# A change to a kernel

A Trainium2 kernel in raw Bass. Each change is traced through the code before it is run; then its result is given, and at the end why.

## The inputs

From the reference program:

~~~python
kernel_name = 'mk_macaron_d1_jaxref_r8_ac37a9'
_drawn_inputs = setup_inputs
def setup_inputs(seed: int=0):
    np.random.seed(seed)
    _w = jnp.asarray
    def _L0_attn_setup():
        import jax, jax.numpy as jnp
        import numpy as np
        D_MODEL = 128
        NUM_HEADS = 16
        D_K = D_MODEL // NUM_HEADS
        BATCH, SEQ = (2, 256)
        key = jax.random.key(seed)
        k = jax.random.split(key, 5)
        std = np.sqrt(2.0 / (D_MODEL + D_MODEL)).astype(np.float32)
        return {'x': jax.random.normal(k[0], (BATCH, SEQ, D_MODEL), dtype=jnp.float32), 'WQ': jax.random.normal(k[1], (D_MODEL, D_MODEL), dtype=jnp.float32) * std, 'WK': jax.random.normal(k[2], (D_MODEL, D_MODEL), dtype=jnp.float32) * std, 'WV': jax.random.normal(k[3], (D_MODEL, D_MODEL), dtype=jnp.float32) * std, 'WO': jax.random.normal(k[4], (D_MODEL, D_MODEL), dtype=jnp.float32) * std}
    _L0_attn_in = _L0_attn_setup()
    def _L0_ffn_setup():
        import jax, jax.numpy as jnp
        import numpy as np
        B, T, D, H, E, TOPK = (2, 256, 128, 256, 8, 2)
        key = jax.random.key(seed)
        ks = jax.random.split(key, 5)
        s_in = 1.0 / np.sqrt(D)
        s_hid = 1.0 / np.sqrt(H)
        return {'x': jax.random.normal(ks[0], (B, T, D), dtype=jnp.float32), 'gate_w': jax.random.normal(ks[1], (E, D), dtype=jnp.float32) * s_in, 'w1': jax.random.normal(ks[2], (E, H, D), dtype=jnp.float32) * s_in, 'w2': jax.random.normal(ks[3], (E, D, H), dtype=jnp.float32) * s_hid, 'w3': jax.random.normal(ks[4], (E, H, D), dtype=jnp.float32) * s_in}
    _L0_ffn_in = _L0_ffn_setup()
    _d = {'L0_attn_x': _L0_attn_in['x'], 'L0_attn_WQ': _L0_attn_in['WQ'], 'L0_attn_WK': _L0_attn_in['WK'], 'L0_attn_WV': _L0_attn_in['WV'], 'L0_attn_WO': _L0_attn_in['WO'], 'L0_ffn_gate_w': _L0_ffn_in['gate_w'], 'L0_ffn_w1': _L0_ffn_in['w1'], 'L0_ffn_w2': _L0_ffn_in['w2'], 'L0_ffn_w3': _L0_ffn_in['w3']}
    _x0 = _d['L0_attn_x']
    _d['L0_attn_x'] = jax.random.normal(jax.random.fold_in(jax.random.key(seed), 1), (16, 256, 128), dtype=_x0.dtype)
    del _x0
    return _d
def setup_inputs(seed=0):
    import zlib
    import numpy as np
    out = dict(_drawn_inputs(seed))
    spreads = {}
    factors = {}
    for name, (base, spread) in spreads.items():
        noise = np.random.default_rng([zlib.crc32(name.encode()), seed]).standard_normal(out[name].shape)
        drawn = base * np.exp(spread * noise) if base else spread * noise
        out[name] = jnp.asarray(drawn.astype(out[name].dtype))
    for name, factor in factors.items():
        out[name] = (out[name] * factor).astype(out[name].dtype)
    return out
~~~

## The kernel

This version passes the check below. Parts that the changes do not touch are left out, as marked.

~~~python
from contextlib import ExitStack
import numpy as np
import concourse.bass as bass
from concourse import mybir
F32 = mybir.dt.float32
F16 = mybir.dt.float16
BF16 = mybir.dt.bfloat16
I32 = mybir.dt.int32
ALU = mybir.AluOpType
ACT = mybir.ActivationFunctionType
AX = mybir.AxisListType
P = 128
D = 128
SEQ = 256
HEADS, DK = 16, 8
E, HID = 8, 256
TILES = 4
GTOK = TILES * P
CHUNKS = E * HID // P
LAG = 3
HG = 4
PAIRS = 8
HALF = 64
WSCALE = 256.0
EPS = 1e-5
NEG = -1.0e30
MLIMIT = 60000.0
SM_SCALE = DK ** -0.5
# ... lines 29 to 38 stand in the diff
NTMAX = max(NT)
RTMAX = max(RT)
ETILES = RTMAX * P // SLOTS
Y_TILE = tuple(sum(NT[:s]) for s in range(SETS))
Y_SECOND = Y_TILE[SECOND]
Y_DENSE = (0, E * BLOCKS[0])
U_TILE = tuple(y + E * BLOCKS[0] for y in Y_TILE)
U_SECOND = U_TILE[SECOND]
# ... lines 47 to 52 left out
D_Y = 2
D_IO = 4
D_YG = 4
D_XT = 6
# ... lines 57 to 63 left out
def done(n, depth=0):
    return n + 1 + depth
def build_macaron(nc, x_in, w_up1, w_up3, w_down, w_small, out, batches):
    groups = batches * SEQ // GTOK
    assert groups == GROUPS and batches == 2 * GROUPS
    rows = [n * SLOTS for n in NT]
    sorted_x = [nc.dram_tensor(f"sorted_x{k}", (rows[k], 2 * D), F16, kind="Internal").ap() for k in range(SETS)]
    qk_rows = [nc.dram_tensor(f"qk_rows{k}", (P, 4, GTOK), F16, kind="Internal").ap() for k in range(2)]
    sorted_y = [nc.dram_tensor(f"sorted_y{k}", (rows[k], D), F32, kind="Internal").ap() for k in range(SETS)]
    ctx = ExitStack()
    with ctx:
        def sb(name, shape, dt):
            return ctx.enter_context(nc.sbuf_tensor(name, shape, dt))
        def sem(name):
            return ctx.enter_context(nc.semaphore(name))
        X = sb("X", [P, groups * TILES * D], F32)
# ... lines 80 to 101 left out
        before = sb("before", [P, E, E], F32)
        tile_no = sb("tile_no", [P, NTMAX, E - 1], F32)
        stats = sb("stats", [P, TILES, 6], F32)
        meanvar = sb("meanvar", [P, TILES, 2], F32)
        var_eps = sb("var_eps", [P, TILES], F32)
        minus_half = sb("minus_half", [P, TILES], F32)
        rstd = sb("rstd", [P, TILES], F32)
        xn = sb("xn", [P, TILES, D], F32)
# ... lines 110 to 112 left out
        r_meanvar = sb("r_meanvar", [P, GROUPS, TILES, 2], F32)
        r_var_eps = sb("r_var_eps", [P, GROUPS, TILES], F32)
        r_rstd = sb("r_rstd", [P, GROUPS, TILES], F32)
        r_shift = sb("r_shift", [P, GROUPS, TILES], F32)
        r_xn = sb("r_xn", [P, 2, TILES, D], F32)
# ... lines 118 to 141 left out
        zc = sb("zc", [P, 2, 2, PAIRS, GTOK], F16)
# ... lines 143 to 151 left out
        on = sb("on", [P, 2, D], F32)
# ... lines 153 to 192 left out
        consts = sem("consts")
# ... lines 194 to 196 left out
        rstd_done = sem("rstd_done")
        xn_done = sem("xn_done")
# ... lines 199 to 206 left out
        y_added = sem("y_added")
# ... lines 208 to 219 left out
        r_mean = sem("r_mean")
        r_eps_added = sem("r_eps_added")
        r_rstd_done = sem("r_rstd_done")
# ... lines 223 to 228 stand in the diff
        gate_step = sem("gate_step")
        gate_diff = sem("gate_diff")
# ... lines 231 to 254 left out
        qk_stored = [sem("q_stored"), sem("k_stored")]
        zc_done = [sem("zc_done0"), sem("zc_done1")]
        vaug_set = sem("vaug_set")
        zc_set = sem("zc_set")
        out_done = sem("out_done")
        held = sem("held")
        def hold(eng, what, value):
            eng.wait_ge(what, value)
            eng.sem_inc(held, 1)
# ... lines 264 to 268 left out
        CONSTS = 22
# ... lines 270 to 277 left out
        def m0_use(g, which=0):
            if g < 2 or g == 2 and which < 3:
                return M0_ATT + 4 * g + which
            if g == groups - 1:
                return M0_ATT + (37, 38, 39, 42)[which]
            return M0_ATT + 6 * g - 6 + which + (2 if which == 3 else 0)
# ... lines 284 to 288 left out
        def x_place(s, i):
            k = Y_TILE[s] + i - (Y_SECOND if s >= SECOND else 0)
            ring, first = (xt_second, D_XT) if s >= SECOND else (xt_first, 0)
# ... lines 292 to 298 left out
        EARLY = 2 * TILES
# ... lines 300 to 322 left out
            return 4 * b - 1
        def max_use(b):
# ... lines 325 to 330 stand in the diff
            g = b // 2 - 2
            return g if b % 2 == 0 and 0 <= g < LATE else None
# ... lines 333 to 336 left out
        def _(sp):
            xv = x_in.rearrange("(t p) d -> p t d", p=P)
            Xv = X[:, :].rearrange("p (t d) -> p t d", d=D)
            for g in range(groups):
                sp.dma_start(Xv[:, g * TILES:(g + 1) * TILES, :], xv[:, g * TILES:(g + 1) * TILES, :])\
                    .then_inc(x_loaded[g], 16)
                if g == 0:
                    sp.dma_start(wsmall_f[:, :], w_small).then_inc(small_loaded, 16)
            def fill(k):
                sp.dma_start(sorted_x[k].rearrange("(t p) d -> p t d", p=P),
                             zeros[:, :].unsqueeze(1).broadcast_to([P, rows[k] // P, 2 * D])).then_inc(zeroed[k], 16)
            sp.wait_ge(consts, 1)
# ... lines 349 to 354 left out
            def blank_values():
                row_of = value_row[:, :, :].rearrange("p a b -> p (a b)")
                sp.dma_start(vaug[:, :, :, :, :].rearrange("p a b c d -> p (a b c d)").rearrange("p (n c) -> p n c", c=2 * D),
                             row_of.unsqueeze(1).broadcast_to([P, 16, 2 * D])).then_inc(vaug_set, 16)
            def blank_keys():
                sp.wait_ge(w_lo, 13)
                for par in range(2):
                    for side, what in ((0, zeros), (1, ones_h)):
                        sp.dma_start(zc[:, par, side].rearrange("p a b -> p (a b)").rearrange("p (n c) -> p n c", c=2 * D),
                                     what[:, :].unsqueeze(1).broadcast_to([P, 16, 2 * D])).then_inc(zc_set, 16)
            sp.wait_ge(consts, 18)
            blank_values()
            blank_keys()
            def load(s, i):
                x, loaded, _ = x_place(s, i)
                if tile_before(s, i) is not None:
                    sp.wait_ge(h3_ready, done(tile_before(s, i)))
                sp.dma_start_transpose(x, sorted_x[s][i * SLOTS:(i + 1) * SLOTS, :]).then_inc(loaded, 16)
            def store(s, i):
                y, _ = y_place(s, i)
                sp.wait_ge(y_copied, done(Y_TILE[s] + i, D_Y))
                sp.dma_start(sorted_y[s][i * SLOTS:(i + 1) * SLOTS, :].rearrange("(u p) d -> p u d", p=P), yb[:, y])\
                    .then_inc(y_stored[y], 16)
            def keep_products(g, par, which):
# ... lines 379 to 385 stand in the diff
                hold(sp, qk_stored[side], 16 * (g + 1))
                if not isinstance(g, int) or g > 1:
                    hold(sp, st_ready, done(PAIRS * (2 * g - 3) + 4 * half + 3))
                src = qk_rows[par].rearrange("(h i) c t -> i c h t", i=2 * DK)
                pairs = slice(4 * half, 4 * half + 4)
# ... lines 391 to 396 stand in the diff
                for a in range(2):
                    r = HALF * (a + 1) - 1
                    sp.dma_start(zc[r:r + 1, (q // 2) % 2, 0, :, e * SEQ:(e + 1) * SEQ],
# ... lines 400 to 417 left out
            def experts(tiles, beside=None, first_loads=lambda s, i: -D_XT):
                for k in range(-D_XT, len(tiles)):
                    for j, (s, i) in enumerate(tiles):
                        if max(j - D_XT, first_loads(s, i)) == k:
                            if i == 0:
                                sp.wait_ge(scattered[s], 16 * 2 * RT[s])
                            load(s, i)
                    if k >= LAG:
                        store(*tiles[k - LAG])
                    if beside:
                        beside(k)
# ... lines 429 to 452 stand in the diff
                    fill(b // 2 - 2)
            experts([(s, i) for s in (2, 3) for i in range(NT[s])])
            ov = out.rearrange("(t p) d -> p t d", p=P)
            def finished(t, n):
                sp.dma_start(ov[:, t:t + n, :], Xv[:, t:t + n, :]).then_inc(out_done, 16)
            def dense_finished(m):
                sp.wait_ge(y_added, done(Y_DENSE[1] + E * m + E - 1, D_Y))
                finished(D0[1] + 2 * m, 2)
            def routed_finished(s, t, n):
                sp.wait_ge(x_sum, 2 * (A_TILE[s] + t + n))
# ... lines 463 to 472 left out
            sp.wait_ge(out_done, 16 * 10)
        @block.gpsimd
        def _(pool):
            ps = nc.gpsimd
            ps.memset(zeros[:, :], 0.0).then_inc(consts, 1)
            ps.memset(minus_half[:, :], -0.5).then_inc(consts, 1)
            ps.memset(ident[:, :], 0.0).then_inc(consts, 1)
            pool.wait_ge(consts, 3)
            ps.affine_select(out=ident[:, :], in_=ident[:, :], compare_op=ALU.not_equal, fill=1.0, base=0,
                             pattern=[[-1, P]], channel_multiplier=1).then_inc(consts, 1)
            pool.wait_ge(consts, 4)
            ps.tensor_copy(ident_h[:, :], ident[:, :]).then_inc(consts, 1)
            ps.tensor_copy(ident_b[:, :], ident[:, :]).then_inc(consts, 1)
            def routing_constants():
                ps.iota(rank[:, :, :], pattern=[[0, ALL], [-1, E]], base=E, channel_multiplier=0,
                        allow_small_or_imprecise_dtypes=True).then_inc(consts, 1)
                ps.memset(ones_b[:, :], 1.0).then_inc(consts, 1)
                ps.memset(earlier[:, :], 1.0).then_inc(consts, 1)
                ps.memset(chosen[:, RTMAX, :], 0.0).then_inc(consts, 1)
                ps.memset(before[:, :, :], 1.0).then_inc(consts, 1)
                ps.iota(bounds[:, :, :], pattern=[[0, E], [SLOTS, ETILES]], base=0, channel_multiplier=0,
                        allow_small_or_imprecise_dtypes=True).then_inc(consts, 1)
# ... lines 495 to 514 left out
            def layer_norm(n):
                hold(pool, ln_mean, TILES * (n + 1))
                ps.tensor_scalar(var_eps[:, :], meanvar[:, :, 1], EPS, None, ALU.add).then_inc(eps_added, 1)
                pool.wait_ge(eps_added, done(n))
                ps.tensor_tensor(rstd[:, :], var_eps[:, :], minus_half[:, :], ALU.pow).then_inc(rstd_done, 1)
            def route_norm(s, g, buf):
# ... lines 521 to 527 left out
                pool.wait_ge(r_eps_added, done(n))
                ps.tensor_tensor(r_rstd[:, buf, :], r_var_eps[:, buf, :], minus_half[:, :], ALU.pow)\
                    .then_inc(r_rstd_done, 1)
                if s == 0:
                    pool.wait_ge(r_rstd_done, done(n))
# ... lines 533 to 543 left out
            def scatter(s, t, pace=None, ks=range(2)):
                if t == 0 and 0 in ks:
                    pool.wait_ge(rows_done, s + 1)
                    pool.wait_ge(xs_lo, GROUPS * (s // SECOND) + -(-(R0[s] + RT[s]) // TILES))
                    pool.wait_ge(zeroed[s], 16)
                for k in ks:
                    if pace is not None:
                        pace(2 * t + k)
                    ps.indirect_dma_start(
                        out=sorted_x[s],
                        out_offset=bass.IndirectOffsetOnAxis(ap=row[:, s, k, t:t + 1], axis=0),
                        in_=xs[:, R0[s] + t, :], in_offset=None).then_inc(scattered[s], 16)
            def gather(s, t, ks=range(2)):
# ... lines 557 to 562 left out
                for k in ks:
                    ps.indirect_dma_start(
                        out=yg[:, a % D_YG, k, :], out_offset=None, in_=sorted_y[s],
# ... lines 566 to 577 stand in the diff
                    pool.wait_ge(rstd_done, done(n))
                ps.tensor_scalar(xn[:, t, :], X[:, (TILES * n + t) * D:(TILES * n + t + 1) * D], meanvar[:, t, 0:1],
                                 rstd[:, t:t + 1], ALU.subtract, ALU.mult).then_inc(xn_done, 1)
# ... lines 581 to 590 stand in the diff
                                 negmax[:, q % 2].rearrange("p h a s -> p s (h a)")[:, 0:2, :],
                                 -MLIMIT, MLIMIT, ALU.max, ALU.min).then_inc(clamp_done, 1)
            def normalise_rows(g, buf, t):
                if t == 0:
                    pool.wait_ge(r_rstd_done, done(GROUPS + g))
                    pool.wait_ge(xs_lo, GROUPS + g)
                ps.tensor_scalar(r_xn[:, g % 2, t, :], X[:, (TILES * g + t) * D:(TILES * g + t + 1) * D],
                                 r_meanvar[:, buf, t, 0:1], r_rstd[:, buf, t:t + 1], ALU.subtract, ALU.mult)\
                    .then_inc(r_xn_done, 1)
            def step(b, q, G, scores=True, ln=True, gathers=(), route=None, scatters=(None, ())):
                first, moments = scatters
# ... lines 602 to 643 left out
            for d in range(2 * RT[3]):
                pool.wait_ge(hi_done, done(U_TILE[2] + LAG + 6 * d // 10, D_H))
# ... lines 646 to 650 left out
        def _(act):
# ... lines 652 to 654 left out
            act.sem_inc(y_copied, D_Y)
# ... lines 656 to 661 left out
            def x_high(use, par):
                act.wait_ge(m0_ready, done(use))
                s_.activation(xh[:, par, :], bank[:, B_M0, :], ACT.Copy).then_inc(m0_hi, 1)
            def normalise_first(g):
                act.wait_ge(r_scaled, g + 1)
                if g >= 2:
                    act.wait_ge(xs_lo, g - 1)
                for t in range(TILES):
                    s_.activation(r_xn[:, g % 2, t, :], X[:, (TILES * g + t) * D:(TILES * g + t + 1) * D], ACT.Identity,
# ... lines 671 to 678 stand in the diff
                    .then_inc(xs_hi, 1)
            def transposed_first(g):
                act.wait_ge(rt_ready, g + 1)
# ... lines 682 to 721 left out
            def y_weigh(p, m, e):
                n, k = U_DENSE[p] + E * m + e, Y_DENSE[p] + E * m + e
                act.wait_ge(y_ready, done(n, D_HID))
                if k >= D_YW:
                    act.wait_ge(y_added, done(k - D_YW, D_Y))
# ... lines 727 to 729 left out
            def experts(s, end, beside=None):
                for i in range(NT[s]):
                    y_copy(s, i)
                    ahead(U_TILE[s] + i + LAG, 0, end)
                    if i + LAG == NT[s] - 1 and s == 3:
                        block_copy(1, 0)
                    if beside:
                        beside(i + LAG)
# ... lines 738 to 747 left out
            def weight_high(k):
                for n, w in enumerate((w1h, w3h, w2h)):
                    act.wait_ge(w_loaded[3 * k + n], 16)
# ... lines 751 to 757 stand in the diff
                if g >= 4:
                    weight_high(g - 4)
                if g == 6:
                    tanh(0, 0, R0[1])
            transposed_first(GROUPS - 1)
            block_copy(0, 0)
# ... lines 764 to 770 stand in the diff
                act.wait_ge(m0_ready, done(m0_use(G, 1)))
                s_.activation(qksplit[:, par, 1, :], bank[:, B_M0, :], ACT.Copy, scale=1.0 / WSCALE)\
                    .then_inc(m0_hi, 1)
            def k_high(G, par):
                act.wait_ge(m0_ready, done(m0_use(G, 2)))
                s_.activation(qksplit[:, par, 2, :], bank[:, B_M0, :], ACT.Copy, scale=1.0 / WSCALE)\
                    .then_inc(m0_hi, 1)
            def v_copy(G, par):
                act.wait_ge(m0_ready, done(m0_use(G, 3)))
# ... lines 780 to 782 left out
            def o_copy(b, q, half):
                act.wait_ge(pv_done, done(4 * b + 2 * half + 1, D_PT))
# ... lines 785 to 795 left out
            def step(b, q, G, prev=True, route=None, ready=None):
                late = route is not None and route < LATE
                for u in range(PAIRS):
# ... lines 799 to 832 left out
                    if route is not None:
                        if u == (6 if late else 4):
# ... lines 835 to 858 stand in the diff
            o_copy(batches - 1, 3, 1)
            def last_group(slot):
                if slot == 3:
                    tanh(3, R0[3], RT[3])
# ... lines 863 to 876 left out
        def _(dve):
# ... lines 878 to 880 left out
            dve.sem_inc(y_added, D_Y)
# ... lines 882 to 885 left out
            def x_tile(t, n=1):
                return X[:, bass.ds(t * D, n * D)]
            def ln_stat(n, t, tile):
                v_.bn_stats(stats[:, t, :], x_tile(tile)).then_inc(ln_stats, 1)
            def ln_mean_of(n, t):
                hold(dve, ln_stats, TILES * n + t + 1)
                v_.bn_aggr(meanvar[:, t, :], stats[:, t, :]).then_inc(ln_mean, 1)
            def x_low(n_hi, use, par):
                dve.wait_ge(m0_hi, done(n_hi))
                v_.tensor_tensor(xl[:, par, :], bank[:, B_M0, :], xh[:, par, :], ALU.subtract)\
                    .then_inc(m0_freed, 1)
            def hi_use(g):
                return 3 * g
# ... lines 899 to 936 left out
            def first(src, peak, which, hot, t0, n):
# ... lines 938 to 956 left out
            def places(s):
                n = RT[s]
                dve.wait_ge(m0_ready, done(M0_SUMS[s]))
                total = bank[:, B_M0, n * E:(n + 1) * E]
                link(v_.tensor_tensor(over[:, :, :], total.unsqueeze(2).broadcast_to([P, E, ETILES]),
                                      bounds[:, :, :], ALU.is_gt))
                link(v_.tensor_reduce(ntiles[:, :], over[:, :, :], AX.X, ALU.add))
                link(v_.tensor_tensor(shares[:, :, :], ntiles[:, :].unsqueeze(1).broadcast_to([P, E, E]),
                                      before[:, :, :], ALU.mult))
                link(v_.tensor_reduce(start[:, :], shares[:, :, :], AX.X, ALU.add))
                v_.scalar_tensor_tensor(place[:, 0:n, :],
                                        start[:, :].unsqueeze(1).broadcast_to([P, n, E]), float(SLOTS),
                                        bank[:, B_M0, 0:n * E].rearrange("p (a b) -> p a b", b=E),
                                        ALU.mult, ALU.add).then_inc(m0_freed, 1)
# ... lines 971 to 977 left out
            def tile_experts(s):
                n = NT[s]
                link(v_.tensor_tensor(passed[:, 0:n, :], tile_no[:, 0:n, :],
                                      start[:, 1:E].unsqueeze(1).broadcast_to([P, n, E - 1]),
                                      ALU.is_ge))
                link(v_.tensor_reduce(expert[:, 0:n], passed[:, 0:n, :], AX.X, ALU.add))
                v_.tensor_scalar(woffset[:, s, 0:n], expert[:, 0:n], float(HID), None, ALU.mult)\
                    .then_inc(tiles_done, 1)
# ... lines 986 to 1005 left out
            def product(n):
# ... lines 1007 to 1010 left out
                v_.scalar_tensor_tensor(prod[:, n % D_H], bank[:, B_H3 + n % 2, :], 1.0 / WSCALE,
                                        silu[:, n % D_H], ALU.mult, ALU.mult).then_inc(prod_done, 1)
            def add(s, t):
                a = A_TILE[s] + t
                buf, tile = a % D_YG, R0[s] + t
                dve.wait_ge(gathered[buf], 32 * (a // D_YG + 1))
                for k in range(2):
                    v_.scalar_tensor_tensor(x_tile(tile), yg[:, buf, k, :],
                                            weight[:, s // SECOND, k, tile:tile + 1],
                                            x_tile(tile), ALU.mult, ALU.add).then_inc(x_sum, 1)
                    dve.wait_ge(x_sum, 2 * a + k + 1)
            def weighted_add(p, m, e):
                k = Y_DENSE[p] + E * m + e
                dve.wait_ge(y_weighted, 2 * (k + 1))
                if e > 0:
                    dve.wait_ge(y_added, done(k - 1, D_Y))
                tiles = x_tile(D0[p] + 2 * m, 2)
                v_.tensor_tensor(tiles, yw[:, k % D_YW, :], tiles, ALU.add).then_inc(y_added, 1)
# ... lines 1029 to 1044 left out
            def weight_low(k):
                cols = slice(k * 512, (k + 1) * 512)
                for n, (hi, lo) in enumerate(((w1h, w1l), (w3h, w3l), (w2h, w2l))):
                    dve.wait_ge(w_hi, 2 + 3 * k + n)
                    v_.scalar_tensor_tensor(lo[:, cols], wstage[:, 3 * k + n, :], WSCALE, hi[:, cols],
                                            ALU.mult, ALU.subtract).then_inc(w_lo, 1)
# ... lines 1051 to 1057 stand in the diff
                    logits_first(g - 2)
                if g == 5:
                    dve.wait_ge(rg_copied, 4)
                    dve.wait_ge(consts, 15)
                    highest(0, R0[1])
# ... lines 1063 to 1072 stand in the diff
                    weight_low(0)
                if g == 6:
                    weights(0, 0, 0, R0[1])
                    combine(0)
            weight_low(1)
            tile_experts(0)
# ... lines 1079 to 1084 left out
            product(2)
            low_part(1)
# ... lines 1087 to 1104 stand in the diff
                dve.wait_ge(m0_hi, done(3 * G + 1))
                v_.scalar_tensor_tensor(qksplit[:, par, 0, :], bank[:, B_M0, :], 1.0 / WSCALE,
                                        qksplit[:, par, 1, :], ALU.mult, ALU.subtract).then_inc(m0_freed, 1)
            def k_low(G, par):
                dve.wait_ge(m0_hi, done(3 * G + 2))
                v_.scalar_tensor_tensor(qksplit[:, par, 3, :], bank[:, B_M0, :], 1.0 / WSCALE,
                                        qksplit[:, par, 2, :], ALU.mult, ALU.subtract).then_inc(m0_freed, 1)
            def row_max(b, q, k, b0=B_S):
                dve.wait_ge(s_ready, done(PAIRS * b + k))
                v_.tensor_reduce(negmax[:, q % 2, k],
                                 bank[:, b0:b0 + 2, 0:384].rearrange("p a (s k) -> p a s k", k=P),
                                 AX.X, ALU.max, negate=True).then_inc(s_reduced, 1)
            def combine_max(b, q):
                dve.wait_ge(s_reduced, done(PAIRS * b + PAIRS - 1, D_S))
                part = negmax[:, q % 2].rearrange("p h a s -> p s (h a)")
                v_.tensor_tensor(part[:, 1, :], part[:, 1, :], part[:, 2, :], ALU.min).then_inc(m_combined, 1)
            def o_norm(b, use):
                view = bank[:, B_Y[0]:B_Y[0] + 2, :].rearrange("p b (h r) -> p b h r", r=32)
                dve.wait_ge(m1_ready, done(use))
                v_.reciprocal(rden[:, :, :], view[:, :, :, DK]).then_inc(rden_done, 1)
# ... lines 1125 to 1132 left out
            def step(b, q, G, prev=True, adds=(), route=None, ready=None, buf=None):
                odd = q % 2 == 1
                late = route is not None and route < LATE
                for k in range(PAIRS):
# ... lines 1137 to 1147 left out
                    if odd and G_ok(G + 2):
                        if k == delayed(b):
                            x_low(hi_use(G + 2), m0_use(G + 2), (q // 2) % 2)
                        if k == 2 + delayed(b):
                            q_low(G + 2, (q // 2) % 2)
                        if k == 4 + delayed(b):
# ... lines 1154 to 1160 stand in the diff
                        if k == 0:
                            if not late:
                                dve.wait_ge(m1_freed, m1_use(b))
                                row_stats(route, buf, range(TILES))
                            row_means(1, route, buf, range(2 if late else 0, TILES))
                        if route >= BY_POOL:
# ... lines 1167 to 1197 left out
                    if not odd and G_ok(G + 2):
# ... lines 1199 to 1201 left out
                        if k == (0 if prev else 1):
                            for t in range(TILES):
                                ln_mean_of(G + 2, t)
                    if odd and G_ok(G + 3) and k in (3, 5):
                        for t in range(k - 3, k - 1):
                            ln_stat(G + 3, t, TILES * (G + 3) + t)
            def paced_adds(unit):
# ... lines 1209 to 1249 stand in the diff
            o_norm(batches, M1_TAIL)
            second(R0[3], RT[3], 3)
            product(U_SECOND)
            product(U_SECOND + 1)
            low_part(U_SECOND)
            x_add(batches, M1_TAIL + 2)
            product(U_SECOND + 2)
# ... lines 1257 to 1259 left out
            def last_group(unit):
# ... lines 1261 to 1283 left out
                paced_adds(unit)
            units(U_SECOND + LAG, U_DENSE[1] + LAG, last_group)
            dense(1, paced_adds)
        @block.tensor
        def _(pe):
            t_ = nc.tensor
# ... lines 1290 to 1296 stand in the diff
                    last = t_.transpose(bank[:, B_M0, t * P:(t + 1) * P], xn[:, t, :], ident[:, :])
                last.then_inc(m0_ready, 1)
# ... lines 1299 to 1320 left out
            def transpose_first(g):
                pe.wait_ge(xs_lo, g + 1)
# ... lines 1323 to 1330 left out
            def transpose_rows(g, halves=range(2)):
# ... lines 1332 to 1334 left out
                if 1 in halves:
                    pe.wait_ge(xs_lo, GROUPS + g + 1)
# ... lines 1337 to 1433 left out
            def dense_down(p, m, e):
# ... lines 1435 to 1437 left out
                elif p == 1:
                    pe.wait_ge(y_copied, done(sum(NT) - 2 + n, D_Y))
                down(U_DENSE[p] + n, e * HID)
            def experts(s, beside=None):
                for i in range(NT[s]):
                    tile_down(s, i)
                    later = i + LAG - NT[s]
                    if later < 0:
                        tile_up(s, i + LAG, (lambda: block_parts(1, 0)) if s == 3 and later == -1 else None)
                    elif s in (0, 2):
                        tile_up(s + 1, later)
                    elif s == 3:
                        dense_up(1, 0, later)
                    if beside:
                        beside(i + LAG)
# ... lines 1453 to 1466 left out
            pe.wait_ge(consts, 6)
            pe.wait_ge(w_lo, 1)
            transpose_first(0)
            for g in range(1, GROUPS):
                if g == 5:
                    pe.wait_ge(consts, 15)
# ... lines 1473 to 1476 left out
            block_parts(0, 0)
            pe.wait_ge(rg_copied, GROUPS)
# ... lines 1479 to 1485 stand in the diff
            dense(0, first_columns)
            WQ, WK, WV, WO = (slice(k * D, (k + 1) * D) for k in range(4))
            def project(G, par, which):
                use = m0_use(G, 1 + which)
                pe.wait_ge(m0_freed, use)
                if which < 2:
                    w = (WQ, WK)[which]
                    last = split_product(bank[:, B_M0, :], wsh[:, w], wsl[:, w], xh[:, par, :], xl[:, par, :])
                else:
                    for t in range(TILES):
                        toks = slice(t * P, (t + 1) * P)
                        last = split_product(bank[:, B_M0, toks], xh[:, par, toks], xl[:, par, toks],
                                             wsh[:, WV], wsl[:, WV])
                last.then_inc(m0_ready, 1)
            def side(a):
                return slice(HALF * a, HALF * (a + 1))
# ... lines 1502 to 1508 stand in the diff
                    q0 = e * SEQ + qb * P
                    for a in range(2):
                        rows = slice(HALF * a, HALF * (a + 1) - 1)
                        for g in range(2):
                            t_.matmul(bank[side(g), b0 + a, qb * P:(qb + 1) * P + qb * P],
                                      zc[rows, par, 0, u, q0 + HALF * g:q0 + HALF * (g + 1)],
# ... lines 1515 to 1595 left out
            def step(b, q, G, prev=True, route=None, ready=None):
# ... lines 1597 to 1600 left out
                for u in range(PAIRS):
# ... lines 1602 to 1645 left out
                    if u == 7:
# ... lines 1647 to 1649 left out
                        if not odd and G_ok(G + 2) and not delayed(b + 1):
                            x_transpose(G + 2, m0_use(G + 2))
                        if b == ROUTED:
# ... lines 1653 to 1684 stand in the diff
            o_back(batches, 0, M1_TAIL, range(FRONT, HG))
            pe.wait_ge(exp_done, done(PAIRS * batches - 1, D_ST))
            tile_up(2, 0)
# ... lines 1688 to 1723 left out
~~~

## The check

Each version is built for the chip and then run in the instruction-level simulator with its race detector on. The run must end, and the outputs must be finite and agree with the reference within bounds. A version can fail by a data race, a semaphore race, a deadlock, NaN or inf, wrong values, a read of memory that it has not written, or a refusal by the build. The simulator fills memory that was never written with NaN and refuses most reads of bytes that still belong to an earlier tile.

## Change 1, to the kernel above

~~~diff
--- before.py
+++ after.py
@@ -29,10 +29,10 @@
 SLOTS = 256
 GROUPS = 8
 ALL = GROUPS * TILES
-R0 = (0, 16, 0, 16)
+R0 = (4, 16, 0, 16)
 RT = (12, 16, 16, 10)
 SETS, SECOND = 4, 2
-D0 = (12, 26)
+D0 = (0, 26)
 DT = (4, 6)
 BLOCKS = tuple(n // 2 for n in DT)
 NT = tuple((2 * n * P + E * (SLOTS - 1)) // SLOTS for n in RT)
@@ -223,6 +223,8 @@
         r_shift_made = sem("r_shift_made")
         r_scaled = sem("r_scaled")
         r_xn_first = sem("r_xn_first")
+        r_xn_late = sem("r_xn_late")
+        xn_dense = sem("xn_dense")
         r_xn_done = sem("r_xn_done")
         xs_hi = sem("xs_hi")
         xs_lo = sem("xs_lo")
@@ -325,6 +327,9 @@
             return m1_use(b) + 2
         M1_TAIL = m1_use(batches)
         LATE, BY_POOL = GROUPS - 2, 4
+        MERGED = 2
+        def zc_count(half, groups):
+            return 96 * (groups if half == 0 else max(0, groups - MERGED))
         def routed_in(b):
             return b // 2 - 1 if b % 2 and b > 1 else None
         def finished_in(b):
@@ -379,7 +384,7 @@
                 hold(sp, m0_freed, m0_use(g, 1 + which) + 1)
                 for half in range(2):
                     if not isinstance(g, int) or g > 1:
-                        hold(sp, zc_done[half], 96 * (g - 1))
+                        hold(sp, zc_done[half], zc_count(half, g - 1))
                 comps = slice(2 * which, 2 * which + 2)
                 sp.dma_start(qk_rows[par][:, comps, :], qksplit[:, par, comps]).then_inc(qk_stored[which], 16)
             def stack(g, par, half, side):
@@ -391,6 +396,12 @@
                 for r, part in enumerate(((1, 1, 0), (2, 3, 2))[side]):
                     sp.dma_start(zc[r:P:8, par, side, pairs, :], src[:, part, pairs, :])\
                         .then_inc(zc_done[half], 16)
+            def stack_whole(g, par, side, rows):
+                hold(sp, qk_stored[side], 16 * (g + 1))
+                src = qk_rows[par].rearrange("(h i) c t -> i c h t", i=2 * DK)
+                for r in rows:
+                    part = ((1, 1, 0), (2, 3, 2))[side][r]
+                    sp.dma_start(zc[r:P:8, par, side], src[:, part]).then_inc(zc_done[0], 16)
             def place_max(b, q):
                 hold(sp, m1_freed, (max_use(b - 1) + 1) if not isinstance(b, int) or b > 0 else 1)
                 e = q % 2
@@ -429,24 +440,24 @@
                 for tile in tiles[-LAG:]:
                     store(*tile)
             def first_groups(k):
+                if k == NT[0] - 1:
+                    for which in range(2):
+                        keep_products(0, 0, which)
+                if k == NT[0] + 1:
+                    sp.wait_ge(zc_set, 64)
+                if NT[0] + 1 <= k < NT[0] + 4:
+                    n = 2 * (k - NT[0] - 1)
+                    for side, r in (divmod(n, 3), divmod(n + 1, 3)):
+                        stack_whole(0, 0, side, [r])
                 if k == Y_SECOND - LAG - 1:
                     for which in range(2):
-                        keep_products(0, 0, which)
-                if k == Y_SECOND - LAG:
-                    sp.wait_ge(consts, CONSTS)
-                    sp.wait_ge(zc_set, 64)
-                    for half in range(2):
-                        for side in range(2):
-                            stack(0, 0, half, side)
+                        keep_products(1, 1, which)
             def second_set(s, i):
                 return Y_TILE[s] - 2 + max(0, i - 1) if s > 0 else -D_XT
             experts([(s, i) for s in range(SECOND) for i in range(NT[s])], first_groups, second_set)
-            keep_products(1, 1, 0)
+            for side in range(2):
+                stack_whole(1, 1, side, range(3))
             place_max(0, 0)
-            keep_products(1, 1, 1)
-            for half in range(2):
-                for side in range(2):
-                    stack(1, 1, half, side)
             for b in range(batches):
                 step(b, b % 4, b // 2)
                 if b in (8, 10):
@@ -566,12 +577,34 @@
                         in_offset=bass.IndirectOffsetOnAxis(ap=row[:, s, k, t:t + 1], axis=0))\
                         .then_inc(gathered[a % D_YG], 16)
             routing_constants()
-            for g in range(GROUPS):
+            def route_norm_pair(g):
+                both = slice(g, g + 2)
+                hold(pool, r_mean, TILES * (g + 2))
+                ps.tensor_scalar(r_var_eps[:, both, :], r_meanvar[:, both, :, 1], EPS, None, ALU.add)\
+                    .then_inc(r_eps_added, 2)
+                pool.wait_ge(r_eps_added, g + 2)
+                ps.tensor_tensor(r_rstd[:, both, :], r_var_eps[:, both, :],
+                                 minus_half[:, :].unsqueeze(1).broadcast_to([P, 2, TILES]), ALU.pow)\
+                    .then_inc(r_rstd_done, 2)
+            def normalise_first(g):
+                pool.wait_ge(r_rstd_done, g // 2 * 2 + 2)
+                pool.wait_ge(xs_lo, g - 1)
+                for t in range(TILES):
+                    ps.tensor_scalar(r_xn[:, g % 2, t, :], X[:, (TILES * g + t) * D:(TILES * g + t + 1) * D],
+                                     r_meanvar[:, g, t, 0:1], r_rstd[:, g, t:t + 1], ALU.subtract, ALU.mult)\
+                        .then_inc(r_xn_late, 1)
+            for g in range(BY_POOL):
                 route_norm(0, g, g)
+            for g in range(BY_POOL, GROUPS, 2):
+                route_norm_pair(g)
+            for g in range(BY_POOL, GROUPS):
+                normalise_first(g)
             for t in range(RT[0]):
                 scatter(0, t, first_pace)
             for t in range(RT[1]):
                 scatter(1, t, lambda n: first_pace(2 * RT[0] + n))
+                if t == 5:
+                    layer_norm(0)
             masks()
             def normalise(n, t):
                 if t == 0:
@@ -581,10 +614,10 @@
             for d, (s, t, k) in enumerate(GATHERS[0]):
                 pool.wait_ge(y_ready, done(gather_unit(0, d), D_HID))
                 gather(s, t, [k])
-                if d in (10, 20):
-                    layer_norm(d // 20)
+                if d == 10:
+                    layer_norm(1)
                     for tile in range(TILES):
-                        normalise(d // 20, tile)
+                        normalise(1, tile)
             def clamp(b, q):
                 hold(pool, m_combined, done(b))
                 ps.tensor_scalar(negmax_h[:, q % 2],
@@ -671,8 +704,10 @@
                                   bias=r_shift[:, g, t:t + 1], scale=r_rstd[:, g, t:t + 1])\
                         .then_inc(r_xn_first, 1)
             def rows_high(s, g):
-                if s == 0:
+                if s == 0 and g < BY_POOL:
                     act.wait_ge(r_xn_first, TILES * (g + 1))
+                elif s == 0:
+                    act.wait_ge(r_xn_late, TILES * (g - BY_POOL + 1))
                 else:
                     act.wait_ge(r_xn_done, TILES * (g + 1))
                 s_.activation(xs[:, bass.ds(TILES * g, TILES), 0:D], r_xn[:, g % 2], ACT.Copy)\
@@ -751,7 +786,8 @@
                     s_.activation(w[:, k * 512:(k + 1) * 512], wstage[:, 3 * k + n, :], ACT.Copy,
                                   scale=WSCALE).then_inc(w_hi, 1)
             for g in range(GROUPS):
-                normalise_first(g)
+                if g < BY_POOL:
+                    normalise_first(g)
                 rows_high(0, g)
                 if g >= 1:
                     transposed_first(g - 1)
@@ -764,7 +800,7 @@
             for i in range(LAG):
                 ahead(i, 0, U_SECOND)
             def second_gates(n):
-                if n == 8:
+                if n == 7:
                     tanh(1, R0[1], RT[1])
             dense(0, U_SECOND, second_gates)
             def q_high(G, par):
@@ -835,24 +871,27 @@
                             rows_high(1, route)
                         if u == 6 and not late:
                             transposed(route)
-            def first_groups(slot):
-                first = NT[1] - 6
-                if slot == first:
+            def dense_group(slot):
+                if slot == 12:
                     x_high(m0_use(0), 0)
-                if slot == first + 1:
+                if slot == 14:
                     q_high(0, 0)
-                if slot == first + 2:
+                if slot == 16:
                     k_high(0, 0)
-                if slot == first + 3:
+                if slot == 18:
                     act.wait_ge(vaug_set, 16)
                     v_copy(0, 0)
-            experts(0, U_SECOND)
-            experts(1, U_SECOND, first_groups)
+            def next_group(slot):
+                if slot == 17:
+                    x_high(m0_use(1), 1)
+                if slot == 18:
+                    q_high(1, 1)
+                if slot == 19:
+                    k_high(1, 1)
+            experts(0, U_SECOND, dense_group)
+            experts(1, U_SECOND, next_group)
             s_.activation(warm[:, 0:1], wsmall_f[:, 0:1], ACT.Exp)
-            x_high(m0_use(1), 1)
-            q_high(1, 1)
             max_copy(0, 0, 0)
-            k_high(1, 1)
             for b in range(batches):
                 step(b, b % 4, b // 2, prev=b > 0, route=routed_in(b), ready=finished_in(b))
             s_.activation(warm[:, 1:2], wsmall_f[:, 0:1], ACT.Silu)
@@ -1051,7 +1090,7 @@
             def statistics_first(g):
                 dve.wait_ge(x_loaded[g], 16)
                 statistics(0, g, g)
-            for g in range(4):
+            for g in range(6):
                 statistics_first(g)
             for g in range(GROUPS):
                 if g >= 2:
@@ -1063,10 +1102,7 @@
                     second(0, R0[1], 0)
                 rows_low(0, g)
                 if g < 2:
-                    statistics_first(4 + g)
-                if g == 2:
-                    statistics_first(6)
-                    statistics_first(7)
+                    statistics_first(6 + g)
                 if g == 5:
                     places(0)
                     rows_of_tokens(0)
@@ -1087,18 +1123,18 @@
             def second_set(n):
                 if n == 1:
                     weight_low(3)
-                if n == 4:
+                if n == 3:
                     dve.wait_ge(rg_copied, GROUPS)
                     highest(R0[1], RT[1])
-                if n == 6:
+                if n == 5:
                     second(R0[1], RT[1], 1)
+                if n == 8:
+                    places(1)
                 if n == 9:
-                    places(1)
-                if n == 10:
                     rows_of_tokens(1)
+                if n == 11:
+                    tile_experts(1)
                 if n == 12:
-                    tile_experts(1)
-                if n == 13:
                     weights(1, 0, R0[1], RT[1])
             dense(0, second_set)
             def q_low(G, par):
@@ -1154,7 +1190,7 @@
                             k_low(G + 2, (q // 2) % 2)
                     if k == 4 and ready is not None:
                         logits(ready)
-                    for moment, (s, t) in zip((2, 3, 4, 6), adds):
+                    for moment, s, t in adds:
                         if k == moment and 0 <= t < RT[s]:
                             add(s, t)
                     if route is not None:
@@ -1209,41 +1245,57 @@
                 for d, (s, t, k) in enumerate(GATHERS[1]):
                     if k == 1 and unit == gather_unit(1, d) + LAG:
                         add(s, t)
+            def normalise(n, t):
+                if t == 0:
+                    dve.wait_ge(rstd_done, done(n))
+                v_.tensor_scalar(xn[:, t, :], x_tile(TILES * n + t), meanvar[:, t, 0:1], rstd[:, t:t + 1],
+                                 ALU.subtract, ALU.mult).then_inc(xn_dense, 1)
             def first_groups(unit):
+                slot = unit + LAG - U_TILE[0]
+                if slot == 4:
+                    dve.wait_ge(y_added, done(Y_DENSE[1] - 1, D_Y))
+                if slot in (4, 5):
+                    for t in range(2 * slot - 8, 2 * slot - 6):
+                        ln_stat(0, t, t)
+                if slot == 6:
+                    for t in range(TILES):
+                        ln_mean_of(0, t)
+                if slot in (10, 11):
+                    for t in range(2 * slot - 20, 2 * slot - 18):
+                        normalise(0, t)
+                if slot == 13:
+                    x_low(hi_use(0), m0_use(0), 0)
+                if slot == 15:
+                    q_low(0, 0)
+                if slot == 17:
+                    k_low(0, 0)
                 slot = unit + LAG - U_TILE[1]
                 if unit in ADDED:
                     add(0, ADDED.index(unit))
-                for t, moment in enumerate((9, 11, 13, 13, 20, 20, 21, 22)):
+                for t, moment in enumerate((9, 11, 13, 13)):
                     if slot == moment:
-                        ln_stat(t // TILES, t % TILES, t)
-                if slot in (13, 22):
+                        ln_stat(1, t, TILES + t)
+                if slot == 13:
                     for t in range(TILES):
-                        ln_mean_of(slot // 22, t)
+                        ln_mean_of(1, t)
                 if slot == 17:
-                    x_low(hi_use(0), m0_use(0), 0)
+                    x_low(hi_use(1), m0_use(1), 1)
                 if slot == 18:
-                    q_low(0, 0)
+                    q_low(1, 1)
                 if slot == 19:
-                    k_low(0, 0)
+                    k_low(1, 1)
             units(U_TILE[0] + LAG, U_SECOND, first_groups)
             low_part(U_SECOND - 1)
             for k in range(PAIRS):
                 row_max(0, 0, k, score_banks(k))
-                if k == 4:
-                    add(0, EARLY)
-                if k == 5:
-                    x_low(hi_use(1), m0_use(1), 1)
             combine_max(0, 0)
-            q_low(1, 1)
             for k in range(AHEAD):
                 row_max(1, 1, k, score_banks(k))
-                if k == 1:
-                    k_low(1, 1)
-                if k > 0:
-                    add(0, EARLY + k)
+            FIRST_ADDS = [(2 + v, 0, EARLY + v) for v in range(4)] + [(6, 1, 0)]
             for b in range(batches):
                 step(b, b % 4, b // 2, prev=b > 0,
-                     adds=[(1, 2 * b - 3 + v) for v in range(4)] if b % 2 == 0 else (),
+                     adds=() if b % 2 else FIRST_ADDS if b == 0 else
+                     [((2, 3, 4, 6)[v], 1, 2 * b - 3 + v) for v in range(4)],
                      route=routed_in(b), ready=finished_in(b), buf=b // 2 % 2)
             dve.wait_ge(m0_freed, m0_route(GROUPS - 2) + 2)
             highest(R0[3], RT[3])
@@ -1290,7 +1342,10 @@
             pe.sem_inc(y_ready, D_HID)
             pe.sem_inc(pv_done, D_PT)
             def x_transpose(n, use):
-                pe.wait_ge(xn_done, TILES * (n + 1))
+                if n == 0:
+                    pe.wait_ge(xn_dense, TILES)
+                else:
+                    pe.wait_ge(xn_done, TILES * n)
                 if not isinstance(use, int) or use > 0:
                     pe.wait_ge(m0_freed, use)
                 for t in range(TILES):
@@ -1479,7 +1534,7 @@
             for i in range(LAG):
                 dense_up(0, 0, i)
             def first_columns(n):
-                if n == 8:
+                if n == 7:
                     sums(1)
                 if n >= 6:
                     weight_columns(0, PIECE)
@@ -1502,7 +1557,7 @@
             def score_products(b, q, u, G_z=None, b0=B_S, spare=0):
                 par, e = (q // 2) % 2, q % 2
                 if G_z is not None and u % 4 == 0:
-                    pe.wait_ge(zc_done[u // 4], 96 * (G_z + 1))
+                    pe.wait_ge(zc_done[u // 4], zc_count(u // 4, G_z + 1))
                 if not spare or PAIRS * b + u > spare:
                     pe.wait_ge(s_reduced, freed(PAIRS * b + u) - spare)
                 for qb in range(2):
@@ -1653,32 +1708,31 @@
                             sums(2)
                     if b == ROUTED + 2:
                         weight_columns(2, PIECE)
-            def second_columns(slot):
+            def dense_group(slot):
                 if slot >= NT[0] - 8:
                     weight_columns(1, PIECE)
-            def first_groups(slot):
-                first = NT[1] - 6
-                if slot == first:
+                if slot == 12:
                     x_transpose(0, m0_use(0))
-                if first < slot <= first + 3:
-                    project(0, 0, slot - first - 1)
-            experts(0, second_columns)
-            experts(1, first_groups)
+                if slot in (14, 16, 18):
+                    project(0, 0, (slot - 14) // 2)
+            def next_group(slot):
+                if slot == 17:
+                    x_transpose(1, m0_use(1))
+                if slot in (18, 19):
+                    project(1, 1, slot - 18)
+            experts(0, dense_group)
+            experts(1, next_group)
+            pe.wait_ge(consts, CONSTS)
             for k in range(PAIRS):
                 score_products(0, 0, k, 0, score_banks(k), 1)
                 score_masks(score_banks(k))
-                if k == 4:
-                    x_transpose(1, m0_use(1))
-                if k == 6:
-                    project(1, 1, 0)
             for k in range(AHEAD):
                 score_products(1, 1, k, None, score_banks(k), 1)
                 score_masks(score_banks(k))
-                if k == 0:
+                if k == 1:
                     pe.wait_ge(vaug_set, 16)
                     pe.wait_ge(y_copied, done(Y_SECOND - 1, D_Y))
                     max_transpose(0, 0, 0)
-                    project(1, 1, 1)
             for b in range(batches):
                 step(b, b % 4, b // 2, prev=b > 0, route=routed_in(b), ready=finished_in(b))
             values(batches - 1, 3, 3)
~~~

### Trace

1. Hunks in order.
- `R0`/`D0`: dense tiles become 0..3; routed set 0 becomes 4..15.
- New semaphores `r_xn_late`, `xn_dense`.
- `zc_count` and `MERGED`; `keep_products` uses the count.
- `stack_whole` puts all eight pairs on `zc_done[0]`.
- SP: group 0 kept at k = NT[0]-1 and stacked over three trips; group 1 kept at k = 38 and stacked after the experts.
- Pool: paired `route_norm_pair`, its own `normalise_first` for groups 4..7, `layer_norm(0)` inside the scatters.
- ACT: `rows_high` waits and the group 0/1 copies move earlier.
- DVE: statistics, set-1 routing, LN of groups 0/1, low parts and adds move.
- PE: transposes and projections of groups 0/1 go inside the experts; the `zc_done` wait uses `zc_count`; the `CONSTS` wait comes here.

2. Sizes. NT for 12 tiles is (3072+2040)//256 = 19; for 16 it is 23. `Y_TILE` starts 0, 19, 42 and `Y_SECOND` is 42. SP keeps group 0 at k = 18, stacks it at k = 20, 21, 22 (n = 0, 2, 4, giving side/r pairs 00 01, 02 10, 11 12), and keeps group 1 at k = 38. All six rows of group 0 are written.

3. Dense tiles at 0..3. Does LN of group 0 read finished X? DVE waits `y_added, done(Y_DENSE[1] - 1, D_Y)` at slot 4 before `ln_stat(0, ...)`. Group 1 is tiles 4..7, which is set 0's t = 0..3, and its statistics keep moments 9, 11, 13, 13, those that t = 0..3 had before. The `ADDED` units are left out. The scatter's `xs_lo` bound becomes ceil(16/4) = 4, covering tile 15. `tanh(0, 0, R0[1])` and `second(0, R0[1], 0)` still cover 0..15. `rows_of_tokens` is left out.

4. Adds. Step 0 now takes t = 8..11 of set 0 at k = 2..5 and (1,0) at k = 6. The old sequence was 8, 9.. then (1,0), so order on the `gathered` ring is kept. Group 3's tiles 12..15 are t = 8..11, and its statistics run in odd step 1, after step 0 on the DVE.

5. Pool normalisation. For g = 4 the buffer is `r_xn[0]`, last read for group 2; `pool.wait_ge(xs_lo, g - 1)` is 3, so rows 0..2 are done. For g = 7 it is 6. `r_rstd_done` for g = 4, 5 is waited at 6, for 6, 7 at 8; the singles give 4 and each pair adds 2. `rows_high` for g = 4 waits `r_xn_late` 4, for g = 7 waits 16. Each increment has one in-order engine, and the operands are SBUF only, so Pool may use them.

6. Could `layer_norm(0)` at t == 5 of set 1's scatter deadlock? It needs `ln_mean` 4 from DVE slot 6 of set 0, which needs set 0's loads and the dense adds. Set 0's scatters are ahead on Pool, and set 1 is first loaded at k = 17. No cycle shows. `first_pace` is left out.

7. `xn` and `rstd` reuse. Pool's `layer_norm(1)` overwrites `rstd` after `ln_mean` 8, which the DVE produces at set-1 slot 13, behind `normalise(0)` and behind `x_low(0)`; the latter waits on `m0_hi`, hence on the group 0 transpose. So Pool's writes to `xn` follow PE's reads. PE waits `xn_dense` 4 for n = 0 and `xn_done` 4n afterwards; Pool contributes 4 from n = 1 onward. The counts match.

8. Bank B_M0. The order of uses stays x0 q0 k0 v0 x1 q1 k1 on PE, ACT and DVE: slots 12, 14, 16, 18 of set 0, then 17, 18, 19 of set 1 on PE and ACT, with DVE partners behind. `weight_columns` is left out, so it is not judged.

9. Does SP's hold at k = 18 block the pipeline? It needs `k_low(0,0)`, slot 17, tile 14. `store` of tile 15 is issued before `beside(18)`, and that tile's load came earlier. At k = 38 the need is set-1 slot 19, tile 35, whose store is just ahead. No cycle.

10. Counts of `zc_done`. Group 0 adds 6 × 16 = 96 to `zc_done[0]`, group 1 another 96. PE waits `zc_count(0, 1)` = 96 at u = 0 and 0 at u = 4; the first covers all pairs. For group 2, `zc_done[1]` gives 96 and the wait is 96*(3-2). The totals agree.

11. Can group 1's increments meet the 96 wait? Before the change, PE issued `project(1, 1, 0)` at k == 6 and `project(1, 1, 1)` in the AHEAD loop, both behind the u = 0 and u = 4 waits of `score_products(0, 0, ...)`. The chain project → `q_low`/`k_low` → `m0_freed` → `keep_products(1)` → `qk_stored` → `stack(1, ...)` therefore put every group 1 increment after PE had passed 96.

12. Now `next_group` issues both projections at slots 18 and 19 of `experts(1, ...)`, ahead of PE's first score wait. SP then runs `stack_whole(1, 1, side, range(3))` after `hold(sp, qk_stored[side], 32)`. Does anything else stand between? `keep_products(1)` skips the `zc_done` hold because of `g > 1`. The closing `store` calls wait on `y_copied`, up to tile 41: that proves PE finished the last down product, not that it passed the following `zc_done` wait. No SP wait names `zc_done` between trips 20..22 and group 1's stack.

13. The doubt is whether twelve DMAs on `zc_done[0]` can be outstanding together, so that PE's `wait_ge(zc_done[0], 96)` is reached by, say, five of group 0 and one of group 1. The Trainium skill's DMA page says completion is not FIFO per issuing engine, and that two DMAs in flight on one semaphore can satisfy a count before the earlier one has landed. Issue order on SP alone does not settle it. In time the two are some twenty tiles apart, so values would likely be right.

14. The second place in doubt is `keep_products(2, ...)`, holding 96 on `zc_done[0]` before overwriting `qk_rows[0]`. `zc_done[1]` is held at 0 and protects nothing. PE's progress through group 0 rests on the same wait.

15. Weighing. Counts, buffers, engines and slots otherwise close on printed lines. The standing doubt is the shared `zc_done[0]`: group 1's increments lost their order after PE's wait for group 0 when the projections moved ahead of the scores. A detector following increments to waits should report a semaphore race; data races on `zc` and `qk_rows` would follow from it. Doubt remains if same-queue completions are taken as ordered. The forecast is a semaphore race.

Verdict before the run: it fails with a semaphore race (chance of passing: 33 in 100).

### Result

The version passed the check. It also gave the right result on a Trainium2 chip.

## Why change 1 passed

A near version failed with a semaphore race:

~~~text
SemaphoreRace: Activation (I-2105) waits for semaphore $155 r_xn_first >= 16, which can be met by Activation (I-2100) (incremented it to 13), Activation (I-2101) (incremented it to 14), Activation (I-2102) (incremented it to 15), Activation (I-2103) (incremented it to 16) and also by Pool (I-857) (incremented it to 17), Pool (I-858) (incremented it to 18), Pool (I-859) (incremented it to 19), Pool (I-860) (incremented it to 20): on hardware the wait may pass after either.
~~~

From that version to this one:

~~~diff
--- before.py
+++ after.py
@@ -224,4 +224,6 @@
         r_scaled = sem("r_scaled")
         r_xn_first = sem("r_xn_first")
+        r_xn_late = sem("r_xn_late")
+        xn_dense = sem("xn_dense")
         r_xn_done = sem("r_xn_done")
         xs_hi = sem("xs_hi")
@@ -591,5 +593,5 @@
                     ps.tensor_scalar(r_xn[:, g % 2, t, :], X[:, (TILES * g + t) * D:(TILES * g + t + 1) * D],
                                      r_meanvar[:, g, t, 0:1], r_rstd[:, g, t:t + 1], ALU.subtract, ALU.mult)\
-                        .then_inc(r_xn_first, 1)
+                        .then_inc(r_xn_late, 1)
             for g in range(BY_POOL):
                 route_norm(0, g, g)
@@ -703,6 +705,8 @@
                         .then_inc(r_xn_first, 1)
             def rows_high(s, g):
-                if s == 0:
+                if s == 0 and g < BY_POOL:
                     act.wait_ge(r_xn_first, TILES * (g + 1))
+                elif s == 0:
+                    act.wait_ge(r_xn_late, TILES * (g - BY_POOL + 1))
                 else:
                     act.wait_ge(r_xn_done, TILES * (g + 1))
@@ -1246,5 +1250,5 @@
                     dve.wait_ge(rstd_done, done(n))
                 v_.tensor_scalar(xn[:, t, :], x_tile(TILES * n + t), meanvar[:, t, 0:1], rstd[:, t:t + 1],
-                                 ALU.subtract, ALU.mult).then_inc(xn_done, 1)
+                                 ALU.subtract, ALU.mult).then_inc(xn_dense, 1)
             def first_groups(unit):
                 slot = unit + LAG - U_TILE[0]
@@ -1339,5 +1343,8 @@
             pe.sem_inc(pv_done, D_PT)
             def x_transpose(n, use):
-                pe.wait_ge(xn_done, TILES * (n + 1))
+                if n == 0:
+                    pe.wait_ge(xn_dense, TILES)
+                else:
+                    pe.wait_ge(xn_done, TILES * n)
                 if not isinstance(use, int) or use > 0:
                     pe.wait_ge(m0_freed, use)
~~~

The easiest break was two engines feeding one count. Pool takes over `normalise_first` for groups 4 to 7 while ACT keeps 0 to 3. In the near version both incremented `r_xn_first`. ACT's wait for group 3, `TILES * (g + 1)` = 16, could be met by ACT's increments to 13..16 or by Pool's to 17..20. Pool's group 4 waits for `r_rstd_done` 6, which Pool itself raises, and for `xs_lo` 3, so it may run beside ACT's group 3. Twelve from ACT plus four from Pool also make 16.

This version gives Pool `.then_inc(r_xn_late, 1)` and ACT `act.wait_ge(r_xn_late, TILES * (g - BY_POOL + 1))`, counting 4 to 16, so each semaphore has one producer. The same repair moves the DVE's group 0 `normalise` from `xn_done`, which Pool also raises, to `xn_dense`; the message does not name that pair. In the kernel before the change ACT made every `r_xn_first` increment.

The rule behind the message: where all increments are equal, as here, an increment that a wait does not count must be ordered after that wait or after the increments that the wait counts.

The twelve group 0 and group 1 DMAs on `zc_done[0]` drew no report. The printed code orders them: `stack_whole(1, ...)` first holds `qk_stored[side]` at 32, which takes the full count of `keep_products(1)`'s DMA, issued on SP at k = 38 behind group 0's six; all of these use 16 engines, and by the DMA page each engine's increment lands only after its earlier writes. The DMA page's warning, that two DMAs in flight on one semaphore can fill the count early, does not apply here, since group 1's are not issued before group 0's have landed. The chip result was right.

The trace in hindsight. Step 15 went wrong as a forecast. Steps 11 to 13 found that PE's 96 wait no longer precedes `stack_whole(1, 1, side, range(3))`, which the printed code supports. Step 15 then assumed that the checker would report SP's own later DMAs as rival increments, without settling how it treats one issuing queue.

Step 13's example is also false. By the DMA page an engine's increment lands only after its earlier writes, so a complete group 1 DMA cannot stand in for an incomplete group 0 one when both use all 16 engines. Filling the count early would need partial counts, such as one engine at 5, one at 7 and fourteen at 6, which make 96. This version does not have that exposure: `stack_whole(1, ...)` holds `qk_stored[side]` at 32 first, so no engine can be at 7 while another is at 5, and step 14's hold comes later on SP.

Step 5 closed the real risk correctly: `r_xn_late` has Pool alone and `r_xn_first` has ACT alone. It did not ask what one shared semaphore would have done, and step 15 gave that place no weight.

To carry over. When part of a loop moves to another engine, give the moved part its own completion semaphore, or show that its increments are ordered after the old engine's waits or after the increments that those waits count. For DMAs sharing a semaphore, keep the checker's verdict apart from the DMA page's rule for the chip.
